# A change to a kernel

A Trainium2 kernel in Tile. Each change is traced through the code before it is run; then its result is given, and at the end why.

## The inputs

From the reference program:

~~~python
kernel_name = 'mk_gnn_ffn_d1_gnn_r32_d85fd0'
~~~

The reference program's inputs, by name, type and shape:

~~~text
x: float32 [625, 512]
src: int32 [10625]
dst: int32 [10625]
edge_type_8: int32 [10625]
L0_gnn_W_self: float32 [512, 512]
L0_gnn_b_self: float32 [512]
L0_gnn_W_rel: float32 [16, 512, 512]
L0_gnn_b_rel: float32 [16, 512]
L0_ffn_router_w: float32 [16, 512]
L0_ffn_gate_w: float32 [16, 512, 1024]
L0_ffn_up_w: float32 [16, 512, 1024]
L0_ffn_down_w: float32 [16, 1024, 512]
~~~

## The kernel

This version passes the check below. Parts that the changes do not touch are left out, as marked.

~~~python
from contextlib import ExitStack, nullcontext
from itertools import chain, islice
import concourse.bass as bass
import concourse.tile as tile
from concourse import mybir
from concourse.bass import ds, ts
from concourse._compat import with_exitstack
F32 = mybir.dt.float32
BF16 = mybir.dt.bfloat16
F16 = mybir.dt.float16
I32 = mybir.dt.int32
U32 = mybir.dt.uint32
# ... lines 13 to 16 left out
P = 128
N = 625
NT = 5
NP = NT * P
E = 10625
EC = 84
EP = EC * P
D = 512
KD = D // P
R = 8
NX = 16
F = 1024
KF = F // P
EPS = 1e-5
STAGES = ((8,), (4, 7, 8))
CAPS = (((18, 18, 18, 18, 16),), ((8, 8, 8, 8, 7), (7, 7, 7, 7, 6), (3, 3, 3, 3, 3)))
NCH = 88
NOSLOT = 120 * P
AHEAD = 20
HP = P // 2
# ... lines 37 to 44 stand in the diff
SG = 6
CG = 4
AWAY = 4096.0
@with_exitstack
def kernel_body(
    ctx: ExitStack,
    tc: tile.TileContext,
    x: bass.AP,
    src: bass.AP,
    dst: bass.AP,
    rel: bass.AP,
    w_self: bass.AP,
    b_self: bass.AP,
    w_rel: bass.AP,
    b_rel: bass.AP,
    router_w: bass.AP,
    gate_w: bass.AP,
    up_w: bass.AP,
    down_w: bass.AP,
    out: bass.AP,
):
    nc = tc.nc
    PSUM = bass.MemoryType.PSUM
    dram = ctx.enter_context(tc.tile_pool(name="dram", bufs=1, space=bass.MemoryType.DRAM))
    const = ctx.enter_context(tc.tile_pool(name="const", bufs=1))
# ... lines 70 to 75 stand in the diff
    gnn = ctx.enter_context(ExitStack())
    act = gnn.enter_context(tc.tile_pool(name="act", bufs=1))
    h_tab = [dram.tile([R * NP, D], F32, name=f"h_tab{d}") for d in range(2)]
    hn_rows = dram.tile([NP, D], F32, name="hn_rows")
    xs = act.tile([P, NT, D], F32, name="xs")
    for j in range(NT):
        nc.sync.dma_start(xs[:, j, :], x[ts(j, P), :])
    src_i = const.tile([P, EC], I32, name="src_i")
    dst_i = const.tile([P, EC], I32, name="dst_i")
    rel_i = const.tile([P, EC], I32, name="rel_i")
# ... lines 86 to 88 left out
    rw = const.tile([P, KD, NX], F32, name="rw")
    for k in range(KD):
# ... lines 91 to 95 left out
    before = const.tile([P, P], BF16, name="before")
    nc.vector.tensor_scalar(before, diff, 0.0, None, op0=ALU.is_gt)
    ones = const.tile([P, P], BF16, name="ones")
# ... lines 99 to 101 left out
    count_f = const.tile([P, P], F32, name="count_f")
# ... lines 103 to 109 left out
    def layernorm(o, xs, tiles, of=None):
# ... lines 111 to 128 left out
        for i, j in enumerate(tiles):
            to, row = o[:, j, :], xs[:, j, :]
            if of:
                to, row = of(to), row.rearrange("p (k q i) -> p k q i", q=NQ, i=Q)
# ... lines 133 to 144 left out
    quarter = ract.tile([P, 1], F32, name="quarter")
    nc.vector.tensor_scalar(quarter, quarter_i, float(-NQ), None, op0=ALU.add)
    half = ract.tile([P, 1], F32, name="half")
    nc.vector.tensor_scalar(half, diff[:, 0:1], float(-HP), None, op0=ALU.is_le)
    told = ract.tile([P, NT, 2, 5], BF16, name="told")
    token_i = ract.tile([P, NT], I32, name="token_i")
    for j in range(NT):
        nc.vector.tensor_scalar(
            token_i[:, j : j + 1], diff[:, 0:1], -1.0, float(j * P + 1), op0=ALU.mult, op1=ALU.add
        )
    nc.vector.tensor_scalar(
        token_i[:, NT - 1 :], token_i[:, NT - 1 :], valid, None, op0=ALU.mult
    )
    bits = ract.tile([P, NT], I32, name="bits")
    for q, (what, by) in enumerate(((ALU.logical_shift_right, 3), (ALU.bitwise_and, 7))):
# ... lines 160 to 177 stand in the diff
        wd = pool.tile([P, KF, D], F32, name="wd")
        for t, w in ((wgu[:, :, 0, :], gate_w), (wgu[:, :, 1, :], up_w), (wd, down_w)):
# ... lines 180 to 194 stand in the diff
            load = nc.sync.dma_start(wt, w.rearrange("(k p) o -> p k o", p=P))
            loads.append(load.ins)
            bt = gw.tile([P, D], F32, name="bt")
            nc.sync.dma_start(bt, b[None, :].to_broadcast([P, D]))
            return wt, bt
# ... lines 200 to 206 stand in the diff
                nc.tensor.transpose(pT[:, k, :], xn[:, j, ts(k, P)], ident)
            nc.scalar.copy(xT[:, :, ts(j, P)], pT)
        def linear(wt, j):
            o = pg.tile([P, D], F32, name="o", tag="gu")
            for k in range(KD):
                nc.tensor.matmul(o, xT[:, k, ts(j, P)], wt[:, k, :], start=(k == 0), stop=(k == KD - 1))
            return o
        for j in range(NT):
            nc.vector.tensor_tensor(agg[:, ts(j, D)], linear(ws, j), bs, ALU.add)
        def relation(d, r):
            wt, bt = load_w(w_rel[d * R + r], b_rel[d * R + r])
            for j in range(NT):
                hs = goh.tile([P, D], F32, name="hs", bufs=3)
                nc.vector.tensor_tensor(hs, linear(wt, j), bt, ALU.add)
                nc.scalar.dma_start(h_tab[d][r * NP + j * P : r * NP + (j + 1) * P, :], hs)
                yield
        missed = gact.tile([P, 2], F32, name="missed")
        found = [
            (gact.tile([P, NCH], I32, name="rows", tag=f"rows{d}"), gact.tile([P, NCH], F32, name="node", tag=f"node{d}"))
            for d in range(2)
        ]
        def sort(d):
            key, other = (src_i, dst_i) if d == 0 else (dst_i, src_i)
            rows, node = found[d]
# ... lines 231 to 250 left out
            cell = gsort.tile([P, EC], F32, name="cell")
            nc.vector.scalar_tensor_tensor(cell, real, -8.0, bucket, op0=ALU.mult, op1=ALU.add)
            slot = gsort.tile([P, EC], F32, name="slot")
# ... lines 254 to 306 left out
            for g in range(EC // SG):
                cs = ts(g, SG)
                at = gsort.tile([P, SG, P], F16, name="at")
# ... lines 310 to 333 left out
            got = gsort.tile([P, 2, NCH], F32, name="got")
            nc.scalar.copy(got, ps)
            low_i = gsort.tile([P, NCH], I32, name="low_i")
            nc.vector.tensor_copy(low_i, got[:, 1, :])
            part = gsort.tile([P, NCH], I32, name="part")
            nc.vector.tensor_scalar(part, low_i, 7, None, op0=ALU.logical_shift_right)
            nc.vector.scalar_tensor_tensor(rows, got[:, 0, :], 8.0, part, op0=ALU.mult, op1=ALU.add)
            nc.vector.tensor_scalar(rows, rows, -8.0, 0.0, op0=ALU.add, op1=ALU.max)
            nc.vector.tensor_scalar(low_i, low_i, P - 1, None, op0=ALU.bitwise_and)
            nc.vector.tensor_scalar(node, got[:, 0, :], 0.0, float(-P), op0=ALU.is_equal, op1=ALU.mult)
            nc.vector.tensor_tensor(node, node, low_i, ALU.add)
        plan = []
        for d in range(2):
            c = 0
            for g, caps in enumerate(CAPS[d]):
# ... lines 349 to 356 stand in the diff
                g = gin.tile([P, D], F32, name="g")
                nc.gpsimd.indirect_dma_start(
# ... lines 359 to 388 stand in the diff
            nc.vector.tensor_tensor(agg[:, ts(j, D)], agg[:, ts(j, D)], m, ALU.add)
        pieces = chain(sort(0), sort(1))
        next(pieces)
        for r in range(R):
            for _ in relation(0, r):
                next(pieces, None)
        for _ in pieces:
            pass
        missed_b = gsort.tile([P, 2], BF16, name="missed_b")
        nc.vector.tensor_copy(missed_b, missed)
        pc = pr.tile([P, 2], F32, name="pc", tag="pT")
        nc.tensor.matmul(pc, ones, missed_b, start=True, stop=True)
# ... lines 401 to 443 stand in the diff
            nc.vector.max(top[:, j, :], lg[:, j, :])
            nc.vector.max_index(idx[:, j, :], top[:, j, :], lg[:, j, :])
            nc.vector.tensor_tensor(
                hot2[:, j],
                (count_f if j < NT - 1 else count_v)[:, None, :NX].to_broadcast([P, 2, NX]),
                idx[:, j, :2, None].to_broadcast([P, 2, NX]),
# ... lines 450 to 455 stand in the diff
        def place_of(j, place):
            own = small.tile([P, 2, NX], F32, name="own")
            nc.vector.tensor_tensor(
                own, hot2[:, j], place[:, j, None, :].to_broadcast([P, 2, NX]), ALU.mult
            )
            own_f = small.tile([P, 2], F32, name="own_f")
            nc.vector.tensor_reduce(own_f, own, AX.X, ALU.add)
# ... lines 463 to 544 stand in the diff
                for k in range(KF):
                    nc.tensor.matmul(y[: n * Q, :], hidT[:, k, :], wd[:, k, :], start=(k == 0), stop=(k == KF - 1))
                rows, width, to = n * Q, D, out
            else:
                for k in range(KF):
                    for h in range(2):
                        nc.tensor.matmul(
                            y[ts(h, HP), : D // 2], hidT[:, k, :], wd[:, k, ts(h, D // 2)],
# ... lines 553 to 564 stand in the diff
            nc.vector.tensor_scalar(row, token, 0.0, AWAY, op0=ALU.is_equal, op1=ALU.mult)
            nc.vector.tensor_tensor(row, row, token, ALU.add)
            nc.vector.tensor_scalar(row, row, -1.0, None, op0=ALU.add)
            return row
        def by_slot(add, row, step, n):
            for g in range(n):
                nc.vector.tensor_copy(
                    add[ts(g, Q), :], row[ts(g, Q), :].rearrange("p (i s) -> p i s", s=step)[:, :, g]
                )
        def summed(who, name):
            n = who.shape[1]
            weight = mact.tile([P, n], F32, name=f"weight{name}")
            nc.vector.tensor_tensor(weight, who[:, :, 0], who[:, :, 1], ALU.add)
            nc.vector.tensor_tensor(weight, weight, who[:, :, 2], ALU.add)
            return weight
        def softmax():
            low = mact.tile([P, NT], F32, name="low")
            nc.vector.tensor_tensor(low, top[:, :, 1], top[:, :, 0], ALU.subtract)
            ex = mact.tile([P, NT], F32, name="ex")
            nc.scalar.activation(ex, low, AF.Exp)
            den = mact.tile([P, NT], F32, name="den")
            nc.vector.tensor_scalar(den, ex, 1.0, None, op0=ALU.add)
            wt2 = mact.tile([P, NT, 2], F32, name="wt2")
            nc.vector.reciprocal(wt2[:, :, 0], den)
            nc.vector.tensor_tensor(wt2[:, :, 1], ex, wt2[:, :, 0], ALU.mult)
            nc.vector.tensor_scalar(wt2[:, NT - 1], wt2[:, NT - 1], valid, None, op0=ALU.mult)
            nc.vector.tensor_copy(told[:, :, :, 2], wt2)
# ... lines 592 to 602 stand in the diff
        nc.vector.scalar_tensor_tensor(key, place[:, NT, :], float(NX), tie, op0=ALU.mult, op1=ALU.add)
        less = mact.tile([P, NX, NX], F32, name="less")
        nc.vector.tensor_tensor(
            less,
            key[:, None, :].to_broadcast([P, NX, NX]),
            key[:, :, None].to_broadcast([P, NX, NX]),
            ALU.is_lt,
# ... lines 610 to 612 left out
        turn = mact.tile([1, NX, NX], F32, name="turn")
        nc.vector.tensor_tensor(
            turn,
            rank[0:1, None, :].to_broadcast([1, NX, NX]),
            count_f[0:1, :NX, None].to_broadcast([1, NX, NX]),
            ALU.is_equal,
        )
        nc.vector.tensor_tensor(
            turn, turn, count_f[0:1, None, :NX].to_broadcast([1, NX, NX]), ALU.mult
        )
        whose_f = mact.tile([1, NX], F32, name="whose_f")
# ... lines 624 to 629 stand in the diff
        r3, r4, r5 = RANKS[0], RANKS[0] + RANKS[1], RANKS[0] + RANKS[1] + RANKS[2]
        past = 512.0
        for first, units, a, b in (
# ... lines 633 to 639 stand in the diff
            if a:
                nc.vector.scalar_tensor_tensor(t, rank, float(b), t, op0=ALU.add, op1=ALU.mult)
                nc.vector.tensor_tensor(start, start, t, ALU.add)
            else:
                nc.vector.scalar_tensor_tensor(start, t, float(b), start, op0=ALU.mult, op1=ALU.add)
        nc.vector.tensor_scalar(start, start, float(Q), None, op0=ALU.mult)
        def each(v):
            return v[:, None, :].to_broadcast([P, NT, NX])
        def units_of(place, cap, start):
            over, t = row("over"), row("t")
            over_i = mact.tile([P, NX], I32, name="over_i")
            nc.vector.tensor_tensor(t, place[:, NT, :], cap, ALU.subtract)
            nc.vector.tensor_scalar(over_i, t, 0.0, float(P - 1), op0=ALU.max, op1=ALU.add)
# ... lines 653 to 658 left out
            nc.vector.tensor_tensor(jump, jump, cap, ALU.subtract)
            nc.vector.tensor_tensor(jump, jump, start, ALU.subtract)
            slot = mact.tile([P, NT, NX], F32, name="slot")
            nc.vector.tensor_tensor(slot, place[:, :NT, :], each(cap), ALU.is_ge)
            nc.vector.tensor_tensor(slot, slot, each(jump), ALU.mult)
            nc.vector.tensor_tensor(slot, slot, each(start), ALU.add)
            nc.vector.tensor_tensor(slot, slot, place[:, :NT, :], ALU.add)
            pick = mact.tile([P, NT, 2, NX], F32, name="pick")
            for i in range(2):
                nc.vector.tensor_tensor(pick[:, :, i], hot2[:, :, i], slot, ALU.mult)
            slot_f = mact.tile([P, 2 * NT], F32, name="slot_f")
            nc.vector.tensor_reduce(slot_f, pick.rearrange("p j i e -> p (j i) e"), AX.X, ALU.add)
            slot_i = mact.tile([P, 2 * NT], I32, name="slot_i")
            nc.vector.tensor_copy(slot_i, slot_f)
            nc.vector.tensor_scalar(slot_i, slot_i, 5, None, op0=ALU.logical_shift_right)
# ... lines 674 to 679 stand in the diff
            nc.vector.tensor_tensor(
                mine,
                count_f[:, None, :n].to_broadcast([P, 2 * NT, n]),
                unit[:, :, None].to_broadcast([P, 2 * NT, n]),
                ALU.is_equal,
            )
            return mine
        def table(mine, what, pw, name):
            n, m = mine.shape[2], what.shape[3]
            val = mact.tile([P, 2 * NT, n, m], BF16, name=f"val{name}")
            nc.vector.tensor_tensor(
                val,
                mine[:, :, :, None].to_broadcast([P, 2 * NT, n, m]),
                what.rearrange("p j i q -> p (j i) q")[:, :, None, :].to_broadcast([P, 2 * NT, n, m]),
                ALU.mult,
            )
            for c in range(2 * NT):
                mm = nc.tensor.matmul(pw, at[:, c, :], val[:, c], start=(c == 0), stop=(c == 2 * NT - 1))
            return mm.ins
        def rows_to_get(who, name):
            n = who.shape[1]
            token = mact.tile([P, n], F32, name=f"token{name}")
            nc.vector.scalar_tensor_tensor(
                token, who[:, :, 0], 8.0, who[:, :, 1], op0=ALU.mult, op1=ALU.add
            )
            piece = mact.tile([P, n], F32, name=f"piece{name}")
            nc.vector.tensor_scalar(piece, token, float(NQ), quarter, op0=ALU.mult, op1=ALU.add)
            get = mact.tile([P, n], I32, name=f"get{name}")
            nc.vector.tensor_scalar(get, piece, 0.0, None, op0=ALU.max)
# ... lines 709 to 749 stand in the diff
        for n, c, e in ((4, C4, C3), (3, C3, C5 + 3), (2, C5 + 3, NU)):
            adds[n] = mact.tile([P, (e - c) // n], I32, name=f"adds{n}")
            by_slot(adds[n], to_row[:, c:e], n, n)
        for g in range(2):
            nc.vector.tensor_copy(
                adds[2][ts(2 + g, Q), :],
                to_row[ts(2 + g, Q), C5 + 3 : NU].rearrange("p (i s) -> p i s", s=2)[:, :, g],
            )
        blocks = []
        for r in ORDER:
            if r == r5:
                blocks += [(r, C5, 3), (r, C5 + 3, 2)]
            elif r >= r4:
                blocks.append((r, C4 + 4 * (r - r4), 4))
# ... lines 764 to 769 left out
        rows = []
# ... lines 771 to 774 left out
        for _ in range(ahead):
            fetch_next()
        first = {4: C4, 3: C3, 2: C5 + 3}
        held = waiting = None
        for r, c, n in blocks:
            if r != held:
# ... lines 781 to 784 left out
                wgu, wd = load_expert(e)
                held = r
            hidT = hidden(n)
            for g in range(n):
                with tc.issue_after(last_hid):
                    xbT = turned(rows.pop(0))
                o, _ = gate_up(wgu, xbT)
                gated(o, weight[:, c + g : c + g + 1], hidT, g)
                fetch_next()
            if waiting is not None:
                down(*waiting)
            i = (c - first[n]) // n
            waiting = (wd, hidT, n, adds[n][:, i : i + 1])
        down(*waiting)
# ... lines 799 to 814 left out
        def all_again():
            room = wts[0].tile([P, KD, 2, F], F32, name="wgu").rearrange("p k s f -> p (k s f)")
            xs, hn, xT = (room[:, i * NT * D : (i + 1) * NT * D] for i in range(3))
            xs, hn = (t.rearrange("p (j d) -> p j d", j=NT) for t in (xs, hn))
            xT = xT.rearrange("p (k n) -> p k n", k=KD)
            ws = wts[0].tile([P, KF, D], F32, name="wd")
# ... lines 821 to 826 left out
            for j in range(NT):
                pT = pr.tile([P, KD, P], F32, name="pT")
# ... lines 829 to 836 left out
            with tc.For_i(0, EC, 1) as c:
                for d, key, other in ((0, src_i, dst_i), (1, dst_i, src_i)):
                    message = work.tile([P, 1], I32, name="message")
                    nc.vector.scalar_tensor_tensor(
                        message, rel_i[:, ds(c, 1)], float(NP), other[:, ds(c, 1)], op0=ALU.mult, op1=ALU.add
                    )
                    node = work.tile([P, 1], F32, name="node")
                    nc.vector.tensor_copy(node, key[:, ds(c, 1)])
                    g = work.tile([P, D], F32, name="ys")
                    nc.gpsimd.indirect_dma_start(
                        out=g, out_offset=None, in_=h_tab[d],
                        in_offset=bass.IndirectOffsetOnAxis(ap=message, axis=0),
                    )
                    for j in range(NT):
                        to = work.tile([P, P], F32, name="xb", bufs=10)
                        nc.vector.tensor_scalar(to, count_f, float(j * P), node, op0=ALU.add, op1=ALU.is_equal)
                        m = py.tile([P, D], F32, name="m", tag="y")
                        nc.tensor.matmul(m, to, g, start=True, stop=True)
                        nc.vector.tensor_tensor(hn[:, j, :], hn[:, j, :], m, ALU.add)
# ... lines 856 to 862 stand in the diff
            none = row("none")
            nc.vector.memset(none, 0.0)
            blocks_past(*units_of(place, none, none))
        with tc.issue_after(last_hid):
            blocks_past(side, ends)
            n_rest = mact.tile([1, 1], I32, name="n_rest")
# ... lines 869 to 873 left out
        with loops(n_rest, 1, "0 or 1"):
            with loops(n_again, 1, "0 or 1"):
                all_again()
            with loops(n_more, NOV, "the blocks past each expert's slots, of 2 * 625 pairs") as b:
# ... lines 878 to 881 left out
                wgu, wd = load_expert(e_val)
                pw = py.tile([P, NQ, 5], F32, name="pw", tag="y")
# ... lines 884 to 888 left out
                weight = summed(who[:, :, 2:], "_b")
                add = mact.tile([P, 1], I32, name="add_b")
                by_slot(add, rows_to_add(token, "_b"), NQ, NQ)
                hidT = hidden(NQ)
                for g in range(NQ):
                    o, _ = gate_up(wgu, turned(fetch(get_i[:, g : g + 1])))
                    gated(o, weight[:, g : g + 1], hidT, g)
                down(wd, hidT, NQ, add)
def kernel(x, src, dst, edge_type_8, L0_gnn_W_self, L0_gnn_b_self, L0_gnn_W_rel, L0_gnn_b_rel,
# ... lines 898 to 921 left out
    args = [
        nc.dram_tensor(k, v.shape, mybir.dt.from_np(v.dtype), kind="ExternalInput").ap()
        for k, v in arrays.items()
    ]
    args.append(nc.dram_tensor("out_0", (NP, D), F32, kind="ExternalOutput").ap())
# ... lines 927 to 930 left out
~~~

## The check

Each version is built for the chip and then run in the instruction-level simulator with its race detector on. The run must end, and the outputs must be finite and agree with the reference within bounds. A version can fail by a data race, a semaphore race, a deadlock, NaN or inf, wrong values, a read of memory that it has not written, or a refusal by the build. The simulator fills memory that was never written with NaN and refuses most reads of bytes that still belong to an earlier tile. Tile gives a tile its slot at its first write; tiles of one tag take their slots in the order in which the code first writes them, while other ready work may be reordered; a deadlock over slots is found when the kernel is built. The race detector takes semaphore waits and drains, with what follows from them, as order. Queue order serves between TensorE's matmuls and transposes, except in the row-tile case below; on another engine it does not order a compute instruction's write after an earlier compute instruction's read, whatever the distance. It also counts as data races, when nothing orders them, two engines on one PSUM bank and 32-partition quadrant, reads included; two matmuls from different row tiles of one tiling mode into one bank and quadrant; and two Pool instructions in which different Q7 cores both read or both write the same 16 partitions, the cores being counted from each operand's start partition. A wait on an engine's compute instruction covers its earlier compute instructions. Most reads of SBUF or PSUM bytes last written under another tensor's name are refused, padding included.

## Change 1, to the kernel above

~~~diff
--- before.py
+++ after.py
@@ -37,8 +37,9 @@
 Q = 32
 NQ = P // Q
 HQ = F // NQ
-RANKS = (5, 6, 3, 1)
-ORDER = [14, 0, 11, 1, 12, 2, 13, 3, 5, 6, 7, 4, 8, 9, 10]
+NS, SU, SA = 2, 3, 2
+RANKS = (4, 6, 3, 1)
+ORDER = [13, 0, 10, 1, 11, 2, 12, 4, 5, 3, 6, 7, 8, 9]
 C4, C3, C5, C2 = 0, 4 * RANKS[2], 4 * RANKS[2] + 3 * RANKS[1], 4 * RANKS[2] + 3 * RANKS[1] + 5
 NU = C2 + 2 * RANKS[0]
 NOV = (2 * N) // P + NX
@@ -70,6 +71,7 @@
     small = ctx.enter_context(tc.tile_pool(name="small", bufs=2))
     ract = ctx.enter_context(tc.tile_pool(name="ract", bufs=1))
     wts = [ctx.enter_context(tc.tile_pool(name="wts0", bufs=1))]
+    right = ctx.enter_context(ExitStack())
     pg = ctx.enter_context(tc.tile_pool(name="pg", bufs=4, space=PSUM))
     pr = ctx.enter_context(tc.tile_pool(name="pr", bufs=2, space=PSUM))
     py = ctx.enter_context(tc.tile_pool(name="py", bufs=2, space=PSUM))
@@ -160,18 +162,18 @@
         nc.vector.tensor_scalar(bits, token_i, by, None, op0=what)
         for i in range(2):
             nc.vector.tensor_copy(told[:, :, i, q], bits)
+    step_f = ract.tile([P, SU + 1], F32, name="step_f")
+    nc.vector.tensor_scalar(step_f, count_f[:, : SU + 1], float(Q), None, op0=ALU.mult)
     token_4 = ract.tile([P, NT], F32, name="token_4")
     nc.vector.tensor_scalar(token_4, token_i, float(NQ), None, op0=ALU.mult)
     tie = ract.tile([P, NX], F32, name="tie")
-    nc.vector.tensor_scalar(tie, count_f[:, :NX], 0.0, 65536.0, op0=ALU.is_equal, op1=ALU.mult)
+    nc.vector.tensor_scalar(tie, count_f[:, :NX], float(NS), 65536.0, op0=ALU.is_lt, op1=ALU.mult)
     nc.vector.tensor_tensor(tie, tie, count_f[:, :NX], ALU.add)
-    slot_q = const.tile([P, NQ, NQ, Q], BF16, name="slot_q")
-    nc.vector.tensor_copy(
-        slot_q, count_f.rearrange("p (g t) -> p g t", t=Q)[:, :, None, :].to_broadcast([P, NQ, NQ, Q])
-    )
+    slot_q = const.tile([P, NQ, Q], BF16, name="slot_q")
+    nc.vector.tensor_copy(slot_q, count_f[:, None, :Q].to_broadcast([P, NQ, Q]))
     n_again = const.tile([1, 1], I32, name="n_again")
     early = []
-    def load_expert(e):
+    def load_expert(e, queue=None):
         pool = wts[0]
         wts.append(wts.pop(0))
         wgu = pool.tile([P, KD, 2, F], F32, name="wgu")
@@ -180,15 +182,17 @@
             s = w[e] if isinstance(e, int) else w[ds(e, 1)].rearrange("o k f -> (o k) f")
             behind = tc.issue_after(early.pop(0)) if early else nullcontext()
             with behind:
-                nc.sync.dma_start(t, s.rearrange("(k p) f -> p k f", p=P))
+                (queue or nc.sync).dma_start(t, s.rearrange("(k p) f -> p k f", p=P))
         return wgu, wd
     agg = act.tile([P, NT * D], F32, name="agg")
     with gnn:
-        gw = gnn.enter_context(tc.tile_pool(name="gw", bufs=2))
-        gact = gnn.enter_context(tc.tile_pool(name="gact", bufs=1))
-        gsort = gnn.enter_context(tc.tile_pool(name="gsort", bufs=2))
+        sorting = right.enter_context(ExitStack())
+        gw = sorting.enter_context(tc.tile_pool(name="gw", bufs=2, side="right"))
+        gsort = sorting.enter_context(tc.tile_pool(name="gsort", bufs=2, side="right"))
         goh = gnn.enter_context(tc.tile_pool(name="goh", bufs=3))
-        gin = gnn.enter_context(tc.tile_pool(name="gin", bufs=AHEAD))
+        messages = gnn.enter_context(ExitStack())
+        gact = messages.enter_context(tc.tile_pool(name="gact", bufs=1))
+        gin = messages.enter_context(tc.tile_pool(name="gin", bufs=AHEAD))
         loads = []
         def load_w(w, b):
             wt = gw.tile([P, KD, D], F32, name="wt")
@@ -200,7 +204,7 @@
         ws, bs = load_w(w_self, b_self)
         xn = agg.rearrange("p (j d) -> p j d", j=NT)
         layernorm(xn, xs, range(NT))
-        xT = gact.tile([P, KD, NP], F32, name="xT")
+        xT = gw.tile([P, KD, NP], F32, name="xT", bufs=1)
         for j in range(NT):
             pT = pr.tile([P, KD, P], F32, name="pT")
             for k in range(KD):
@@ -349,8 +353,21 @@
                 for j, cap in enumerate(caps):
                     plan.append((d, STAGES[d][g], c, cap, j))
                     c += cap
-        order = [(d, n, c + i) for d, n, c, cap, _ in plan for i in range(cap)]
-        fetched = []
+        def chunks(p):
+            return [(p[0], p[2] + i) for i in range(p[3])]
+        cell = {(p[0], p[1], p[4]): chunks(p) for p in plan}
+        one, two = STAGES[1][:2]
+        own_cells = [(j, cell[0, R, j]) for j in range(NT)] + [(j, cell[1, one, j]) for j in range(NT - 2)]
+        own_cells.append((0, cell[1, two, 0]))
+        early_of = [[], cell[1, two, 1], cell[1, two, 2]] + [cell[1, one, j] + cell[1, two, j] for j in (3, 4)]
+        late = [cell[1, R, j] for j in range(NT)]
+        relations_of = {(d, c): n for d, n, c0, cap, _ in plan for c in range(c0, c0 + cap)}
+        e3, e4 = early_of[3:]
+        order = [dc for _, cs in own_cells for dc in cs] + early_of[1] + early_of[2] + e3[:3]
+        order += late[0] + e3[3:6] + late[1] + e3[6:11] + late[2] + e3[11:] + late[3] + e4 + late[4]
+        order = [(d, relations_of[d, c], c) for d, c in order]
+        assert len(set(order)) == 2 * NCH
+        fetched = {}
         def gather(count):
             for _ in range(count):
                 d, n, c = order.pop(0)
@@ -359,30 +376,33 @@
                     out=g, out_offset=None, in_=h_tab[d][: n * NP, :],
                     in_offset=bass.IndirectOffsetOnAxis(ap=found[d][0][:, c : c + 1], axis=0),
                 )
-                fetched.append(g)
-        places = {}
-        def collect(cells, pool, tag, done, last=False):
-            for d, _, c0, cap, j in cells:
+                fetched[d, c] = g
+        def collect(cells, pool, tag, done, onto=False):
+            for j, chunks in cells:
                 m = pool.tile([P, D], F32, name="m", tag=tag)
-                if last:
+                if onto:
                     nc.tensor.matmul(m, ident, agg[:, ts(j, D)], start=True, stop=False)
-                for c in range(c0, c0 + cap):
-                    if not fetched:
+                places = []
+                for i, (d, c) in enumerate(chunks):
+                    while (d, c) not in fetched:
                         gather(1)
-                    if (d, c // CG) not in places:
+                    if not places:
+                        n = 1
+                        while n < CG and chunks[i + n : i + n + 1] == [(d, c + n)]:
+                            n += 1
                         to = goh.tile([P, CG, P], F32, name="to")
                         nc.vector.tensor_tensor(
-                            to,
-                            count_f[:, None, :].to_broadcast([P, CG, P]),
-                            found[d][1][:, c // CG * CG : c // CG * CG + CG, None].to_broadcast([P, CG, P]),
+                            to[:, :n],
+                            count_f[:, None, :].to_broadcast([P, n, P]),
+                            found[d][1][:, c : c + n, None].to_broadcast([P, n, P]),
                             ALU.is_equal,
                         )
-                        places[d, c // CG] = to
+                        places = [to[:, k, :] for k in range(n)]
                     nc.tensor.matmul(
-                        m, places[d, c // CG][:, c % CG, :], fetched.pop(0),
-                        start=(c == c0 and not last), stop=(c == c0 + cap - 1),
+                        m, places.pop(0), fetched.pop((d, c)),
+                        start=(i == 0 and not onto), stop=(i == len(chunks) - 1),
                     )
-                    if c == c0 + cap - 1:
+                    if i == len(chunks) - 1:
                         done(j, m)
                     yield
         def added(j, m):
@@ -401,43 +421,50 @@
         again = gsort.tile([1, 1], F32, name="again")
         nc.vector.tensor_reduce(again, pc[0:1, :], AX.X, ALU.max)
         nc.vector.tensor_scalar(n_again, again, 1.0, None, op0=ALU.min)
-        cells = collect(plan[: 3 * NT], py, "y", added)
+        cells = collect(own_cells, py, "y", added)
         def among(relations, n):
             tiles = chain.from_iterable(relation(1, r) for r in relations)
             n_tiles = len(relations) * NT
             for i, _ in enumerate(tiles):
                 for _ in islice(cells, (i + 1) * n // n_tiles - i * n // n_tiles):
                     pass
-        of = [sum(CAPS[0][0]), sum(CAPS[1][0]), sum(CAPS[1][1])]
-        among(range(STAGES[1][0]), of[0] - 8)
-        among(range(STAGES[1][0], STAGES[1][1]), 8 + of[1] - 9)
-        among(range(STAGES[1][1], R), 9 + 20)
+        of = [sum(CAPS[0][0]), sum(CAPS[1][0][:-2]), CAPS[1][1][0]]
+        among(range(one), of[0] - 8)
+        among(range(one, two), 8 + of[1] - 9)
+        among(range(two, R), 9 + of[2])
+        for _ in cells:
+            pass
         early.extend(loads[2:5])
         weights0 = load_expert(0)
-        for _ in cells:
-            pass
+        sorting.close()
+        wts.insert(0, right.enter_context(tc.tile_pool(name="wts1", bufs=1, side="right")))
         hn = agg.rearrange("p (j d) -> p j d", j=NT)
         lg = ract.tile([P, NT, NX], F32, name="lg")
         top = ract.tile([P, NT, 8], F32, name="top")
         idx = ract.tile([P, NT, 8], U32, name="idx")
         hot2 = ract.tile([P, NT, 2, NX], F32, name="hot2")
         mask = ract.tile([P, NT, NX], BF16, name="mask")
-        at0 = ract.tile([P, NT, NQ, P], BF16, name="at0")
-        tok0 = ract.tile([P, NT], F16, name="tok0")
+        mine0 = ract.tile([P, 2 * NT, SU, NS], BF16, name="mine0")
+        tok0 = ract.tile([P, 2 * NT, SU, NS], F16, name="tok0")
+        get0 = ract.tile([P, SU, NS], I32, name="get0")
+        token0 = ract.tile([P, SU, NS], F32, name="token0")
         at = ract.tile([P, 2 * NT, P], BF16, name="at")
-        place = py.tile([P, NT + 1, NX], F32, name="place", tag="y")
+        place = py.tile([P, NT + 2, NX], F32, name="place", tag="y")
+        pw0 = py.tile([P, SU, NS], F32, name="pw0", tag="y")
         def finish(j, m, xs=xs, hn=hn):
             nc.vector.scalar_tensor_tensor(xs[:, j, :], m, 0.0, xs[:, j, :], op0=ALU.max, op1=ALU.add)
             layernorm(hn, xs, [j], parts)
             nc.scalar.dma_start(hn_rows[ts(j, P), :], hn[:, j, :])
             nc.scalar.dma_start(out[ts(j, P), :], xs[:, j, :])
-        def route(j, hn, place, goh):
+        def across(j, hn, goh):
             pT = pr.tile([P, KD, P], F32, name="pT")
             for k in range(KD):
                 nc.tensor.transpose(pT[:, k, :], hn[:, j, ts(k, P)], ident)
             hT = goh.tile([P, KD, P], F32, name="hT", bufs=2)
             nc.scalar.copy(hT, pT)
-            pl = pg.tile([P, NX], F32, name="pl", tag="gu")
+            return hT
+        def route(j, hT):
+            pl = pr.tile([P, NX], F32, name="pl", tag="pT")
             for k in range(KD):
                 nc.tensor.matmul(pl, hT[:, k, :], rw[:, k, :], start=(k == 0), stop=(k == KD - 1))
             nc.vector.tensor_copy(lg[:, j, :], pl)
@@ -450,6 +477,7 @@
                 ALU.is_equal,
             )
             nc.vector.tensor_tensor(mask[:, j], hot2[:, j, 0], hot2[:, j, 1], ALU.add)
+        def placed(j, place):
             for i in range(j):
                 nc.tensor.matmul(place[:, j, :], ones, mask[:, i, :], start=(i == 0), stop=False)
             nc.tensor.matmul(place[:, j, :], before, mask[:, j, :], start=(j == 0), stop=True)
@@ -463,82 +491,85 @@
             own_i = small.tile([P, 2], I32, name="own_i")
             nc.vector.tensor_copy(own_i, own_f)
             nc.vector.tensor_scalar(own_i, own_i, Q - 1, None, op0=ALU.bitwise_and)
-            nc.vector.tensor_copy(own_f, own_i)
+            in_unit = small.tile([P, 2], F32, name="in_unit")
+            nc.vector.tensor_copy(in_unit, own_i)
             nc.vector.tensor_tensor(
                 at[:, 2 * j : 2 * j + 2, :],
-                slot_q[:, 0].rearrange("p q t -> p (q t)")[:, None, :].to_broadcast([P, 2, P]),
-                own_f[:, :, None].to_broadcast([P, 2, P]),
+                slot_q.rearrange("p q t -> p (q t)")[:, None, :].to_broadcast([P, 2, P]),
+                in_unit[:, :, None].to_broadcast([P, 2, P]),
                 ALU.is_equal,
             )
-        def for_first(j):
-            nc.vector.tensor_scalar(
-                at0[:, j], slot_q.rearrange("p g q t -> p g (q t)"), place[:, j, 0:1], None, op0=ALU.is_equal
-            )
-            nc.vector.tensor_tensor(tok0[:, j : j + 1], token_4[:, j : j + 1], mask[:, j, 0:1], ALU.mult)
+            return own_f
+        def fixed(j, own_f):
+            past = small.tile([P, 2, SU + 1], F32, name="past")
+            nc.vector.tensor_tensor(
+                past,
+                own_f[:, :, None].to_broadcast([P, 2, SU + 1]),
+                step_f[:, None, :].to_broadcast([P, 2, SU + 1]),
+                ALU.is_ge,
+            )
+            nc.vector.tensor_tensor(past[:, :, :SU], past[:, :, :SU], past[:, :, 1:], ALU.subtract)
+            pairs = slice(2 * j, 2 * j + 2)
+            nc.vector.tensor_tensor(
+                mine0[:, pairs],
+                past[:, :, :SU, None].to_broadcast([P, 2, SU, NS]),
+                hot2[:, j, :, None, :NS].to_broadcast([P, 2, SU, NS]),
+                ALU.mult,
+            )
+            nc.vector.tensor_scalar(tok0[:, pairs], mine0[:, pairs], token_4[:, j : j + 1], None, op0=ALU.mult)
+        def told_first(units, pairs, all):
+            for c in range(*pairs):
+                nc.tensor.matmul(
+                    pw0[:, units, :], at[:, c, :], tok0[:, c, units, :], start=(c == 0), stop=(c == all - 1)
+                )
+        def get_first(units, tiles):
+            nc.vector.tensor_scalar(get0[:, units], pw0[:, units], quarter, 0.0, op0=ALU.add, op1=ALU.max)
+            for s in range(NS):
+                for g in range(SU)[units]:
+                    nc.gpsimd.indirect_dma_start(
+                        out=xb0[:, g, s, :], out_offset=None, in_=hn_quarters[: tiles * P * NQ],
+                        in_offset=bass.IndirectOffsetOnAxis(ap=get0[:, g, s : s + 1], axis=0),
+                    )
+        def shift_first(place):
+            nc.vector.tensor_tensor(
+                place[:, NT - 1 : NT + 1, :NS], place[:, NT - 1 : NT + 1, :NS],
+                unused[:, None, :].to_broadcast([P, 2, NS]), ALU.subtract,
+            )
         def pairs_of_all(place):
             for i in range(NT):
                 nc.tensor.matmul(place[:, NT, :], ones, mask[:, i, :], start=(i == 0), stop=(i == NT - 1))
-        for j in range(NT + 1):
-            if j < NT:
-                for _ in collect(plan[3 * NT + j : 3 * NT + j + 1], pg, "gu", finish, last=True):
-                    pass
-            if j > 0:
-                route(j - 1, hn, place, goh)
-                for_first(j - 1)
-            if 0 < j < NT:
-                place_of(j - 1, place)
-        pairs_of_all(place)
-        pw0 = pg.tile([P, NQ], F32, name="pw0", tag="gu")
-        for g in range(NQ):
-            for j in range(NT):
-                nc.tensor.matmul(
-                    pw0[:, g : g + 1], at0[:, j, g, :], tok0[:, j : j + 1],
-                    start=(j == 0), stop=(j == NT - 1),
-                )
-        get0 = ract.tile([P, NQ], I32, name="get0")
-        nc.vector.tensor_scalar(get0, pw0, quarter, 0.0, op0=ALU.add, op1=ALU.max)
-        token0 = ract.tile([P, NQ], F32, name="token0")
-        nc.vector.tensor_scalar(token0, pw0, 1.0 / NQ, None, op0=ALU.mult)
-        place_of(NT - 1, place)
-    with ExitStack() as moe:
-        wts.insert(0, moe.enter_context(tc.tile_pool(name="wts1", bufs=1)))
-        wts.insert(1, moe.enter_context(tc.tile_pool(name="wts2", bufs=1)))
-        work = moe.enter_context(tc.tile_pool(name="work", bufs=2))
-        mact = moe.enter_context(tc.tile_pool(name="mact", bufs=1))
-        hn_quarters = hn_rows.rearrange("n (q d) -> (n q) d", q=NQ)
-        def fetch(get):
-            xb = work.tile([P, P], F32, name="xb", bufs=10)
-            nc.gpsimd.indirect_dma_start(
-                out=xb, out_offset=None, in_=hn_quarters,
-                in_offset=bass.IndirectOffsetOnAxis(ap=get, axis=0),
-            )
-            return xb
-        xb0 = [fetch(get0[:, g : g + 1]) for g in range(NQ)]
-        def turned(xb):
-            xbT = work.tile([P, KD, Q], F32, name="xbT", bufs=4)
+        def turned(xb, xbT=None):
+            if xbT is None:
+                xbT = work.tile([P, KD, Q], F32, name="xbT", bufs=4)
             nc.vector.transpose(xbT, xb.rearrange("p (k t) -> p k t", t=Q))
             return xbT
         def gate_up(wgu, xbT):
             o = pg.tile([P, D], F32, name="o", tag="gu")
             for k in range(KD):
-                for c in range(NQ):
-                    last = nc.tensor.matmul(
-                        o[ts(c, Q), :].rearrange("p (s m i) -> p s m i", s=2, i=Q),
-                        xbT[:, k, :],
-                        wgu[:, k].rearrange("p s (m c i) -> p s m c i", c=NQ, i=Q)[:, :, :, c, :],
-                        start=(k == 0), stop=(k == KD - 1),
-                    )
-            return o, last.ins
+                last = gate_up_of(k, o, wgu, xbT)
+            return o, last
+        def gate_up_of(k, o, wgu, xbT):
+            for c in range(NQ):
+                last = nc.tensor.matmul(
+                    o[ts(c, Q), :].rearrange("p (s m i) -> p s m i", s=2, i=Q),
+                    xbT[:, k, :],
+                    wgu[:, k].rearrange("p s (m c i) -> p s m c i", c=NQ, i=Q)[:, :, :, c, :],
+                    start=(k == 0), stop=(k == KD - 1),
+                )
+            return last.ins
         def gated(o, weight, hidT, g):
             sil = work.tile([P, HQ], F32, name="sil")
             nc.scalar.activation(sil, o[:, :HQ], AF.Silu)
             hid = work.tile([P, HQ], F32, name="hid")
-            nc.vector.scalar_tensor_tensor(hid, sil, weight, o[:, HQ:], op0=ALU.mult, op1=ALU.mult)
+            if weight is None:
+                nc.vector.tensor_tensor(hid, sil, o[:, HQ:], ALU.mult)
+            else:
+                nc.vector.scalar_tensor_tensor(hid, sil, weight, o[:, HQ:], op0=ALU.mult, op1=ALU.mult)
             return nc.vector.transpose(hidT[:, :, ts(g, Q)], hid.rearrange("p (m t) -> p m t", t=Q)).ins
         def hidden(n):
             t = work.tile([P, KF, P], F32, name="hidT", bufs=3)
             return t if n == NQ else t.rearrange("p k t -> p (k t)")[:, : KF * n * Q].rearrange("p (k t) -> p k t", k=KF)
-        def down(wd, hidT, n, add):
+        def down(wd, hidT, n, add, weight=None):
             y = py.tile([P, D], F32, name="y")
             ys = work.tile([P, D], F32, name="ys")
             if n > 2:
@@ -553,12 +584,101 @@
                             start=(k == 0), stop=(k == KF - 1),
                         )
                 rows, width, to = P, D // 2, out.rearrange("n (h d) -> (n h) d", h=2)
-            nc.scalar.copy(ys[:rows, :width], y[:rows, :width])
+            if weight is None:
+                nc.scalar.copy(ys[:rows, :width], y[:rows, :width])
+            else:
+                nc.scalar.mul(ys[:rows, :width], y[:rows, :width], weight[:rows])
             nc.gpsimd.indirect_dma_start(
                 out=to, in_=ys[:rows, :width], in_offset=None,
                 out_offset=bass.IndirectOffsetOnAxis(ap=add[:rows], axis=0),
                 bounds_check=NP * D // width - 1, oob_is_err=False, compute_op=ALU.add,
             )
+        hn_quarters = hn_rows.rearrange("n (q d) -> (n q) d", q=NQ)
+        xb0 = ract.tile([P, SU, NS, P], F32, name="xb0")
+        unused = ract.tile([P, NS], F32, name="unused")
+        adding = [collect([(j, early_of[j] + late[j])], pg, "gu", finish, onto=True) for j in range(NT)]
+        def add(j, n):
+            for _ in islice(adding[j], n):
+                pass
+        def rest(j):
+            hT = across(j, hn, goh)
+            yield
+            route(j, hT)
+            yield
+            placed(j, place)
+            yield
+            fixed(j, place_of(j, place))
+            if j < NT - 1:
+                told_first(slice(0, SA), (2 * j, 2 * j + 2), 2 * NT - 2)
+            else:
+                told_first(slice(SA, SU), (2 * j, 2 * j + 2), 2 * NT)
+            yield
+        tiles = [rest(j) for j in range(NT)]
+        add(1, 7)
+        add(2, 7)
+        add(0, 3)
+        add(3, 3)
+        weights = [weights0, load_expert(1, nc.scalar)]
+        add(3, 3)
+        for j, of in enumerate(((3, 3), (3, 3), (4, 4))):
+            next(tiles[j])
+            add(j + 1, 3)
+            next(tiles[j])
+            add(of[0], 3)
+            next(tiles[j])
+            add(of[1], (2, 1, 1)[j])
+            next(tiles[j])
+        for n in (2, 2, 1):
+            next(tiles[3])
+            add(4, n)
+        next(tiles[3])
+        get_first(slice(0, SA), NT - 1)
+        told_first(slice(SA, SU), (0, 2 * NT - 2), 2 * NT)
+        def begun(e, g, xbT=None):
+            o = pg.tile([P, D], F32, name="o", tag="gu")
+            return o, weights[e][0], turned(xb0[:, g, e, :], xbT)
+        xbT0 = ract.tile([P, 2, KD, Q], F32, name="xbT0")
+        add(4, 6)
+        o00, o01 = (begun(0, g, xbT0[:, g]) for g in range(2))
+        add(4, 1)
+        messages.close()
+        work = right.enter_context(tc.tile_pool(name="work", bufs=2, side="right"))
+        mact = right.enter_context(tc.tile_pool(name="mact", bufs=1, side="right"))
+        for i in range(NT - 1):
+            nc.tensor.matmul(place[:, NT + 1, :NS], ones, mask[:, i, :NS], start=(i == 0), stop=(i == NT - 2))
+        nc.vector.tensor_scalar(
+            unused, place[:, NT + 1, :NS], float(SA * Q), float(SA * Q), op0=ALU.min, op1=ALU.subtract
+        )
+        hidT0 = [hidden(SU) for _ in range(NS)]
+        def steps(ks, o):
+            for k in ks:
+                last = gate_up_of(k, *o)
+            return last
+        steps(range(KD), o00)
+        next(tiles[4])
+    with ExitStack() as moe:
+        wts.insert(0, moe.enter_context(tc.tile_pool(name="wts2", bufs=1)))
+        steps((0, 1), o01)
+        gated(o00[0], None, hidT0[0], 0)
+        next(tiles[4])
+        steps((2, 3), o01)
+        o10, o11 = begun(1, 0), begun(1, 1)
+        next(tiles[4])
+        pairs_of_all(place)
+        shift_first(place)
+        steps((0, 1), o10)
+        next(tiles[4])
+        get_first(slice(SA, SU), NT)
+        steps((2, 3), o10)
+        steps(range(KD), o11)
+        gated(o01[0], None, hidT0[0], 1)
+        def fetch(get):
+            xb = work.tile([P, P], F32, name="xb", bufs=10)
+            nc.gpsimd.indirect_dma_start(
+                out=xb, out_offset=None, in_=hn_quarters,
+                in_offset=bass.IndirectOffsetOnAxis(ap=get, axis=0),
+            )
+            return xb
         def rows_to_add(token, name):
             n = token.shape[1]
             row = mact.tile([P, n], F32, name=f"row{name}")
@@ -592,11 +712,6 @@
             nc.vector.tensor_tensor(wt2, wt2, told[:, :, :, 2], ALU.subtract)
             nc.vector.tensor_copy(told[:, :, :, 3], wt2)
             nc.vector.tensor_tensor(told[:, :, :, 4], wt2, told[:, :, :, 3], ALU.subtract)
-        wgu, wd = weights0
-        o0 = []
-        for g in range(NQ - 1):
-            o0.append(gate_up(wgu, turned(xb0[g])))
-        hidT0 = hidden(NQ)
         def row(name):
             return mact.tile([P, NX], F32, name=name)
         key = row("key")
@@ -624,6 +739,7 @@
         nc.vector.tensor_reduce(whose_f, turn, AX.X, ALU.add)
         whose = mact.tile([1, NX], I32, name="whose")
         nc.vector.tensor_copy(whose, whose_f)
+        gated(o10[0], None, hidT0[1], 0)
         cap, start, t = row("cap"), row("start"), row("t")
         nc.vector.tensor_scalar(start, rank, 2.0, float(C2), op0=ALU.mult, op1=ALU.add)
         nc.vector.memset(cap, 2.0 * Q)
@@ -633,7 +749,7 @@
             (r3, 1, 1.0, C3 - 3 * r3 - C2),
             (r4, 1, 1.0, C4 - 4 * r4 - C3 + 3 * r3),
             (r5, 1, 0.0, C5 - C4 - 4 * (r5 - r4)),
-            (NX - 1, -1, 0.0, past),
+            (NX - NS, SU - 5, 0.0, past),
         ):
             nc.vector.tensor_scalar(t, rank, float(first), None, op0=ALU.is_ge)
             nc.vector.scalar_tensor_tensor(cap, t, float(units * Q), cap, op0=ALU.mult, op1=ALU.add)
@@ -674,6 +790,10 @@
             side = mact.tile([P, 2 * NT], F32, name="side")
             nc.vector.tensor_copy(side, slot_i)
             return side, ends
+        gated(o11[0], None, hidT0[1], 1)
+        o02, o12 = begun(0, 2), begun(1, 2)
+        steps(range(KD), o02)
+        last = steps(range(KD), o12)
         side, ends = units_of(place, cap, start)
         def of_units(unit, n, name):
             mine = mact.tile([P, 2 * NT, n], BF16, name=f"mine{name}")
@@ -709,41 +829,33 @@
             return token, get
         mine = of_units(side, NU, "")
         pw = py.tile([P, NU, 2], F32, name="pw", tag="y")
-        with tc.issue_after(o0[1][1]):
-            made = table(mine, told[:, :, :, :2], pw, "_t")
-        with tc.issue_after(made):
-            o0.append(gate_up(wgu, turned(xb0[NQ - 1])))
+        with tc.issue_after(last):
+            table(mine, told[:, :, :, :2], pw, "_t")
         who = mact.tile([P, NU, 2], F32, name="who")
         nc.vector.tensor_copy(who, pw)
         token, get_i = rows_to_get(who, "")
         softmax()
-        val0 = mact.tile([P, NT, 2, 3], BF16, name="val0")
-        nc.vector.tensor_tensor(
-            val0, told[:, :, :, 2:], hot2[:, :, :, 0:1].to_broadcast([P, NT, 2, 3]), ALU.mult
-        )
-        nc.vector.tensor_tensor(val0[:, :, 0, :], val0[:, :, 0, :], val0[:, :, 1, :], ALU.add)
-        pv0 = pr.tile([P, NQ, 3], F32, name="pv0", tag="pT")
-        with tc.issue_after(o0[-1][1]):
-            for g in range(NQ):
-                for j in range(NT):
-                    nc.tensor.matmul(
-                        pv0[:, g, :], at0[:, j, g, :], val0[:, j, 0, :],
-                        start=(j == 0), stop=(j == NT - 1),
-                    )
-        who0 = mact.tile([P, NQ, 3], F32, name="who0")
+        gated(o02[0], None, hidT0[0], 2)
+        last_hid = gated(o12[0], None, hidT0[1], 2)
+        pv0 = pr.tile([P, SU * NS, 3], F32, name="pv0", tag="pT")
+        table(mine0.rearrange("p c g s -> p c (g s)"), told[:, :, :, 2:], pv0, "_0")
+        who0 = mact.tile([P, SU * NS, 3], F32, name="who0")
         nc.vector.tensor_copy(who0, pv0)
-        weight0 = summed(who0, 0)
-        for g in range(NQ):
-            last_hid = gated(o0[g][0], weight0[:, g : g + 1], hidT0, g)
+        nc.vector.tensor_scalar(token0, pw0, 1.0 / NQ, None, op0=ALU.mult)
+        weight0 = summed(who0, "_0").rearrange("p (g s) -> p g s", s=NS)
+        row0 = rows_to_add(token0.rearrange("p g s -> p (g s)"), "_0").rearrange("p (g s) -> p g s", s=NS)
+        add0 = mact.tile([P, NS], I32, name="add0")
+        by0 = mact.tile([P, NS], F32, name="by0")
+        for g in range(SU):
+            nc.vector.tensor_copy(add0[ts(g, Q), :], row0[ts(g, Q), g, :])
+            nc.vector.tensor_copy(by0[ts(g, Q), :], weight0[ts(g, Q), g, :])
         pw_w = pr.tile([P, NU, 3], F32, name="pw_w", tag="pT")
-        with tc.issue_after(o0[-1][1]):
-            table(mine, told[:, :, :, 2:], pw_w, "_w")
+        table(mine, told[:, :, :, 2:], pw_w, "_w")
         who_w = mact.tile([P, NU, 3], F32, name="who_w")
         nc.vector.tensor_copy(who_w, pw_w)
         weight = summed(who_w, "")
-        add0 = mact.tile([P, 1], I32, name="add0")
-        by_slot(add0, rows_to_add(token0, 0), NQ, NQ)
-        down(wd, hidT0, NQ, add0)
+        for e in range(NS):
+            down(weights[e][1], hidT0[e], SU, add0[:, e : e + 1], by0[:, e : e + 1])
         to_row = rows_to_add(token, "")
         nc.vector.tensor_scalar(to_row[:, C5 + 3 :], to_row[:, C5 + 3 :], 2.0, half, op0=ALU.mult, op1=ALU.add)
         adds = {}
@@ -856,7 +968,8 @@
             place = py.tile([P, NT + 1, NX], F32, name="place", tag="y")
             for j in range(NT):
                 finish(j, hn[:, j, :], xs, hn)
-                route(j, hn, place, work)
+                route(j, across(j, hn, work))
+                placed(j, place)
                 place_of(j, place)
             pairs_of_all(place)
             softmax()
~~~

### Trace

1. The hunks in order.
- Constants: `NS, SU, SA = 2, 3, 2`, with new `RANKS` and `ORDER`.
- New stack `right`; new `step_f`; `tie` covers two experts; `slot_q` shrinks; `load_expert` takes a queue.
- `gw` and `gsort` move to the right side; `gact` and `gin` go into `messages`; `xT` moves to `gw`.
- The gather order is rebuilt, `fetched` becomes a dict, and `collect` takes chunk lists.
- `sorting.close()`, then `wts1` on the right. `place` grows to NT+2 rows; `pw0` joins py tag "y"; `pl` moves to pr tag "pT".
- New `placed`, `fixed`, `told_first`, `get_first`, `shift_first`; `down` gains a weight.
- Interleaved `add`/`rest` schedule; `messages.close()`; `work` and `mact` on the right; `wts2` on the left.
- Later hunks: rank table, `pv0`, `add0`, `by0`, two `down` calls, `all_again`.

2. Constants. C4=0, C3=12, C5=30, C2=35, NU=43. r3=4, r4=10, r5=13. ORDER has 14 distinct ranks, 0 to 13, which is NX-NS. Ranks 14 and 15 get cap 2+1+1+1+(3-5)=3 units, or 96 slots, equal to SU*Q.

3. Does the gather order stay within `gin` with bufs=20? Production order:
- early1 (7), early2 (7), e3[:3], late0, e3[3:6], late1, e3[6:11], late2, e3[11:15], late3, e4 (13), late4.

Consumption order:
- add(1,7), add(2,7), then add(0,3), which is late0. Fetching late0 pulls e3[:3] first, so three tiles are held.
- add(3,3) twice covers e3[:6].
- j=0: late1, e3[6:9], e3[9:11].
- j=1: late2, e3[11:14], e3[14].
- j=2: add(3,3) is late3, then e4[:3] and e4[3].
- 2+2+1 reaches e4[:9]; add(4,6) reaches 15; add(4,1) reaches 16.

Tile 4 has 8... by CAPS, e4 = 7+6 = 13, plus 3 late = 16, which matches. Tile 3 has 15+3 = 18, and 3+3+3+2+3+1+3 = 18. The assert counts 88 + 24 + 7 + 7 + 7 + 15 + 13 + 15 = 176 = 2*NCH. Look-ahead never exceeds three tiles.

4. Is `finish(j)` traced before `across(j)`? `done` runs before the last `yield`. Tile 0 finishes in add(0,3). Tiles 1, 2 and 3 finish inside trips j=0, 1 and 2. Tile 4 finishes at add(4,1), ahead of `next(tiles[4])`. Each read of `hn` follows its write.

5. pg slots (tag "gu", 4). m1, m2, m0 and m3 take all four, and m0 is released at finish(0). `pl` no longer uses this tag. m4 is first written in trip j=2, after m0 to m3 have been read. Later o00 and o01 join m4. o00 is gated before o10 is written. o01, o10 and o11 are gated before o02 and o12 are written. At most four are live.

6. `goh` tag "to" (3 slots): can a `places` list stay open across other generators?
- Groups cover up to 4 consecutive chunks. Tile 1 groups as 4,3 and is used up by add(1,7); tile 2 is the same.
- Tile 3 groups as 4,4,4,3,3. After add(3,3) twice, group 2 is half used. late1 allocates one more, so two are live.
- After e3[:11], group 3 has one entry left while late2 allocates; again two are live.
- A slot comes from the free pool, so three suffice.

7. py tag "y" (2 slots) is held by `place` and `pw0`. Every `m` of `own_cells` is drained by `for _ in cells` before either is written. The next "y" tile is `pw = py.tile([P, NU, 2], ..., tag="y")`. It needs a slot from `place` or `pw0`.
- `pw0` is last read by the `token0` line, traced after `pw`. That read needs only `told_first`, but it is traced later than the copy of `pw`.
- `place` is last read in `units_of(place, cap, start)`, before `table`. `all_again` allocates its own `place`. So `place` releases and `pw` can take that slot.
- The first `down` allocates `y` after both `pw` and `pw0` have been read. No cycle arises.

8. Written-bits in `place`. `placed(j)` opens each group with start and closes it before the next. The row NT+1 group and `pairs_of_all` also run whole. A start clears bits, not data. `shift_first` writes fp32 to PSUM with one PSUM input, which is legal. Rows 4 and 5 are both written before it, and `unused` is written earlier from row NT+1.

9. Written-bits in `pw0`, which has its own bank.
- Units 0:2 accumulate c=0..7 with start at c=0, and are read by `get_first`.
- Units 2:3 start at c=0. That clears the bank's bits after the first group has closed; its data stays for `token0`.
- c=8,9 come later without start, and no other start hits that bank in between. `stop` falls on c=9=all-1.
- `tok0` is fp16 against bf16 `at`; the earlier `at0`/`tok0` pair had those same dtypes. Values are 4*token, at most 2500. Multiples of 4 are exact in fp16 at that size.

10. Slot arithmetic. Let n be the count from tiles 0 to 3; then unused = min(n,64)-64. Subtracting it moves tile-4 places up to at least 64, so tile 4 never lands in units 0 and 1. The total row moves by the same amount. `place_of(4)` runs after the shift, at the fourth `next`. Empty slots give token 0, so the row becomes AWAY-1 and the bounds check drops it. The gather index clamps to 0.

11. `get_first(slice(0,SA), 4)` reads `hn_quarters[:2048]`, which is rows 0 to 511. finish(0..3) stored those rows. The largest index is 4*512-4+3 = 2047. The second call follows finish(4).

12. Pool lifetimes.
- Left side: `gin` and `gact` close first, then `goh` and `act` at the end of `with gnn`. `across(4)` uses `goh` and `hn` before that point.
- Afterwards tile 4 touches `hT` of `goh` in `route(4)`: the second `next(tiles[4])` runs inside `with ExitStack() as moe`, after `gnn` has closed. `route(j, hT)` reads `hT[:, k, :]`, a tile of the closed pool `goh`.
- `wts2` has just opened on the left, over the freed bytes. `goh` opened after `act`, whose two tiles take 20 KiB. `wts2` holds 32 KiB + 16 KiB, so it covers the range of `hT`.
- `wts2` is inserted at index 0, so the next `load_expert` writes it.
- The build may refuse a use after the pool's release. Otherwise the load into `wts2` is ordered only behind the release, which was traced before this read. The builder's handling of this is not in the printed lines.

13. SBUF per partition with `gin` and two weight pools open: wts0 48 + wts1 48 + act 20 + gin 40 + goh about 16 (to 6, hs 6, hT 4) + ract about 9 = about 181 KiB, plus `gact`, `small` and `const`, the last of which cannot be totalled. After `messages` closes, `work` (about 31 KiB) and `mact` replace `gin`. Later three weight pools take 144 KiB, as before. During sorting, `gw` takes 30 KiB and the size of `gsort` is not printed.

14. `down` with n=3 uses rows 0:96 of `add0` and `by0`, written by three quadrant copies. The ScalarE multiply reads PSUM with an SBUF pointer, which is legal. The two accumulating scatters share `out`, so they depend on each other.

15. Weighing. Counts, slots, written-bits and arithmetic all close. The open point is step 12, the read of `hT` after `goh` is closed. It is traced on every schedule, and a refusal at build would come first. A race with the `wts2` load is the lesser possibility. The forecast is a refusal by the build, with a real chance that the late read is tolerated and the version passes.

Verdict before the run: the build refuses it (chance of passing: 36 in 100).

### Result

The version passed the check. It also gave the right result on a Trainium2 chip.

## Why change 1 passed

A near version deadlocked:

~~~text
DeadlockException: Deadlock detected!
Tile to_2620 (needed by I-2621, InstTensorTensor from kernel.py::391) is waiting for a slot of tag 'to' (without tag= or offset=, a tile's tag is its name) of pool 'goh' (bufs=3); all of that tag's slots are held by to_2228, to_2392, to_2568.
Tile g_2842 (needed by I-2845, InstDMACopy from kernel.py::375) is waiting for a slot of tag 'g' (without tag= or offset=, a tile's tag is its name) of pool 'gin' (bufs=20); all of that tag's slots are held by g_2616, g_2625, g_2654, g_2659, g_2664, g_2685, g_2692, g_2697, g_2705, g_2734, g_2739, g_2754, g_2759, g_2768, g_2806, g_2811, g_2816, g_2821, g_2826, g_2833.
[cut]
~~~

From that version to this one (the hunks that bear on the fault; 6 others are left out):

~~~diff
--- before.py
+++ after.py
@@ -378,5 +378,4 @@
                 )
                 fetched[d, c] = g
-        places = {}
         def collect(cells, pool, tag, done, onto=False):
             for j, chunks in cells:
@@ -384,18 +383,22 @@
                 if onto:
                     nc.tensor.matmul(m, ident, agg[:, ts(j, D)], start=True, stop=False)
+                places = []
                 for i, (d, c) in enumerate(chunks):
                     while (d, c) not in fetched:
                         gather(1)
-                    if (d, c // CG) not in places:
+                    if not places:
+                        n = 1
+                        while n < CG and chunks[i + n : i + n + 1] == [(d, c + n)]:
+                            n += 1
                         to = goh.tile([P, CG, P], F32, name="to")
                         nc.vector.tensor_tensor(
-                            to,
-                            count_f[:, None, :].to_broadcast([P, CG, P]),
-                            found[d][1][:, c // CG * CG : c // CG * CG + CG, None].to_broadcast([P, CG, P]),
+                            to[:, :n],
+                            count_f[:, None, :].to_broadcast([P, n, P]),
+                            found[d][1][:, c : c + n, None].to_broadcast([P, n, P]),
                             ALU.is_equal,
                         )
-                        places[d, c // CG] = to
+                        places = [to[:, k, :] for k in range(n)]
                     nc.tensor.matmul(
-                        m, places[d, c // CG][:, c % CG, :], fetched.pop((d, c)),
+                        m, places.pop(0), fetched.pop((d, c)),
                         start=(i == 0 and not onto), stop=(i == len(chunks) - 1),
                     )
~~~

The tightest place is tag `to` in `goh` (`bufs=3`) under the interleaved `add` calls. The message shows a new `to` waiting while all three slots are held; a slot comes free only after its holder's last reader has run.

`places = []` per cell and `chunks[i + n : i + n + 1] == [(d, c + n)]` end each `to` inside its cell. At most two are live: one half-used group of tile 3 and one late group.

The near version keyed `places` by `(d, c // CG)`, so aligned groups crossed cells. From `CAPS[1]`, taking this version's gather order and `add` calls (those of the near version are not printed):
- Group 36-39 opens at chunk 39 in `own_cells`, and group 72-75 opens at `late[0]`. Both stay held for `e4` (32-38, 67-72), which leaves one slot.
- Group 80-83 opens in `late[2]` and waits for chunks 82 and 83, which accumulate into tile 3's `m` after 64-66. Those need a fourth `to`.

These are likely to_2228, to_2392 and to_2568, with to_2620 waiting; the message names no chunks. The `gin` line follows, because 22 gathers remain behind the stall against 20 slots. That deadlock was found at build, so no program was produced.

The late read of `hT` in `route(4)` is safe because a tile's release depends on all its accessors, and `wts2` gets slots only at its first write. The build accepted it, and the chip run was right.

The trace in hindsight. Step 12 went wrong: "The build may refuse a use after the pool's release. Otherwise the load into `wts2` is ordered only behind the release, which was traced before this read." It assumed that closing `gnn` fixes the release of `hT` at that line. It then admitted that the builder's handling is not printed, yet step 15 built the forecast of a refusal on it.

Tile schedules on leaving the context and makes a release depend on every accessor of the tile, `route(4)` included. The printed code also shows the first write to `wts2` as `load_expert(e)` under `if r != held`, traced well after that read. The passing version contains this read, and it is no fault.

Step 6 had already closed the real risk with correct groups (4,4,4,3,3) and two live tiles. Step 3's "Tile 4 has 8..." is a slip, corrected in place to 7+6 = 13. The other counts hold on recount.

To carry over. When consumers of a small tag are interleaved, list each tile's last reader and count the live tiles against `bufs`, looking for tiles shared across cells. A read traced after its pool closes, as with `hT` here, is not by itself a refusal: find the first write to the pool opened afterwards before ranking it.
